# A change to a kernel

A Trainium2 kernel in raw Bass. Each change is traced through the code before it is run; then its result is given, and at the end why.

## The inputs

From the reference program:

~~~python
kernel_name = 'mk_conv_seq_d2_conv_nchw256_r2_a24d8c'
~~~

The reference program's inputs, by name, type and shape:

~~~text
x: float32 [8, 128, 32, 32]
L0_conv_theta_w: float32 [128, 128]
L0_conv_theta_b: float32 [128]
L0_conv_phi_w: float32 [128, 128]
L0_conv_phi_b: float32 [128]
L0_conv_g_w: float32 [128, 128]
L0_conv_g_b: float32 [128]
L0_conv_wz_w: float32 [128, 128]
L0_conv_wz_b: float32 [128]
L0_conv_w: float32 []
L1_conv_Wq: float32 [16, 128]
L1_conv_bq: float32 [16]
L1_conv_Wk: float32 [16, 128]
L1_conv_bk: float32 [16]
L1_conv_Wv: float32 [128, 128]
L1_conv_bv: float32 [128]
L1_conv_gamma: float32 []
L1_conv_Wf: float32 [128, 256]
L1_conv_bf: float32 [128]
~~~

## The kernel

This version passes the check below. Parts that the changes do not touch are left out, as marked.

~~~python
from contextlib import ExitStack
import concourse.bass as bass
from concourse import mybir
B, C, N, CK = 8, 128, 1024, 16
P = 128
HALF = N // 2
TPB = HALF // P
KT = N // P
CPB = 4
ROW = 32
KROWS = 3 * ROW
BLOCKS = []
# ... lines 13 to 100 stand in the diff
for _k in range(LAST_STEP):
    for _g in SCHEDULE[_k][0] + SCHEDULE[_k][1]:
# ... lines 103 to 110 stand in the diff
LOAD_X = {0: 1, 6: 2, **{LOOP_FROM + PERIOD * (i - 2) + 7: i + 1 for i in range(2, B - 1)}}
W_THETA, W_PHI, W_G, W_Z, W_F2, W_F1, W_V, W_Q = range(0, 8 * P, P)
W_K = W_Q + CK
W_COLS = 7 * P + 2 * CK
SPLIT_COLS = 5 * P
def build(nc, x, weights_t, columns, qk_bias, g_bias, gates, out):
    f32, f32r = mybir.dt.float32, mybir.dt.float32r
    ALU, ACT, AX = mybir.AluOpType, mybir.ActivationFunctionType, mybir.AxisListType
    with ExitStack() as ctx:
        def sb(name, shape, dt=f32):
            return ctx.enter_context(nc.sbuf_tensor(name, shape, dt))
# ... lines 122 to 138 stand in the diff
        keep = sb("keep", [P, 2])
        ident = sb("ident", [P, P])
        ones = sb("ones", [P, P])
        ones_r = sb("ones_r", [P, P], f32r)
        zero = sb("zero", [P, 1])
        warm = sb("warm", [P, 1])
        x_raw = sb("x_raw", [P, N])
        x_hi = sb("x_hi", [P, N], f32r)
        x_lo = sb("x_lo", [P, N], f32r)
        x_keep_0 = sb("x_keep_0", [P, N])
        x_keep = sb("x_keep", [P, N])
        theta_hi = sb("theta_hi", [P, N], f32r)
        theta_lo = sb("theta_lo", [P, N], f32r)
        phi_hi = sb("phi_hi", [P, N], f32r)
        phi_lo = sb("phi_lo", [P, N], f32r)
        proj_full = sb("proj_full", [P, 2, HALF])
        g_full = sb("g_full", [P, HALF])
        g_hi = sb("g_hi", [P, N], f32r)
        g_lo = sb("g_lo", [P, N], f32r)
        v_full = sb("v_full", [P, HALF])
        v_hi = sb("v_hi", [P, N], f32r)
        v_lo = sb("v_lo", [P, N], f32r)
        q_op = sb("q_op", [KROWS, N], f32r)
        k_op = sb("k_op", [KROWS, N], f32r)
        probs = sb("probs", [P, 2, N])
        pt_hi = sb("pt_hi", [P, 2, KT, HALF], f32r)
        pt_lo = sb("pt_lo", [P, 2, KT, HALF], f32r)
        neg_max = sb("neg_max", [P, 4])
        row_sum = sb("row_sum", [P, 4, TPB])
        r_inv = sb("r_inv", [P, 4, TPB])
        r_hi = sb("r_hi", [P, TPB], f32r)
        r_lo = sb("r_lo", [P, TPB])
        diag_hi = sb("diag_hi", [P, HALF], f32r)
        diag_lo = sb("diag_lo", [P, HALF], f32r)
        r_rows = sb("r_rows", [P, HALF])
        ut = sb("ut", [P, 2, HALF])
        y_full = sb("y_full", [P, HALF])
        y_hi = sb("y_hi", [P, HALF], f32r)
        y_lo = sb("y_lo", [P, HALF], f32r)
        z_full = sb("z_full", [P, HALF])
        z_hi = sb("z_hi", [P, N], f32r)
        z_lo = sb("z_lo", [P, N], f32r)
        f_part = sb("f_part", [P, N])
        o_sb = sb("o_sb", [P, N])
        def theta_of(b):
            return (v_hi, v_lo) if b == 0 else (theta_hi, theta_lo)
# ... lines 185 to 195 stand in the diff
        misc = ctx.enter_context(nc.psum_tensor("misc", [P, HALF], f32))
        weights_loaded = sem("weights_loaded")
        rest_loaded = sem("rest_loaded")
        small_loaded = sem("small_loaded")
        x_loaded = sem("x_loaded")
        ident_ready = sem("ident_ready")
        consts_ready = sem("consts_ready")
# ... lines 203 to 206 left out
        wqk_split = sem("wqk_split")
        setup_done = sem("setup_done")
        wv_split = sem("wv_split")
        x_split = sem("x_split")
        x_kept = sem("x_kept")
        scores_ready = sem("scores_ready")
# ... lines 213 to 216 left out
        pt_lo_ready = sem("pt_lo_ready")
# ... lines 218 to 220 left out
        misc_ready = sem("misc_ready")
        misc_drained = sem("misc_drained")
        op_hi_ready = sem("op_hi_ready")
        proj_split = sem("proj_split")
        first_ready = sem("first_ready")
        first_hi = sem("first_hi")
        x_first = [sem("x_first_0"), sem("x_first_1")]
        x_first_hi = sem("x_first_hi")
# ... lines 229 to 234 stand in the diff
        z_split = sem("z_split")
        out_ready = sem("out_ready")
        stored = [sem("stored_0"), sem("stored_1")]
        def units(k, it):
            return k + 1 + PERIOD * it
        def banks(k, bank, it):
            return 2 * k + bank + 1 + 2 * PERIOD * it
        def blocks(gb, it):
            return gb + 1 + (PERIOD // TPB) * it
        def chunks(gb, c, it):
            return CPB * gb + c + 1 + PERIOD * it
        def groups(group, it):
            n = ORDER[group]
            if not isinstance(it, int) and n < LOOP_GROUPS:
                kind, b, h = group
                n = max(n, ORDER[kind, b + 1, h] - GROUPS_PER_PERIOD)
            return n + 1 + GROUPS_PER_PERIOD * it
        def halves(b, h, it, each=1):
            return each * (2 * b + h + 1) + 2 * each * it
        def ops(kind, b, h, it):
            before = [g for g in ORDER if g[0] in ("q", "k") and ORDER[g] <= ORDER[(kind, b, h)]]
            return len(before) + 4 * it
        def projection(kind, b, h, it):
            return 8 * b + 4 * (kind == "phi") + 2 * h + 2 + 8 * it
        def out_count(gb, it):
            return sum(1 for n in range(gb + 1) if BLOCKS[n][0] == 1) + 2 * it
        def cols(h):
            return slice(h * HALF, (h + 1) * HALF)
        def f(ap):
            return ap.bitcast(f32)
        def steps(engine, emit):
            for k in range(LOOP_FROM):
                emit(k, 0)
            with engine.Fori(0, LOOP_TRIPS) as it:
                for k in range(LOOP_FROM, LOOP_FROM + PERIOD):
                    emit(k, it)
            for k in range(LOOP_TO, LAST_STEP):
                emit(k, 0)
        def slot(gb):
            layer, _, h = BLOCKS[gb]
            return 2 * layer + h
        def last_of_slot(gb):
            layer, b, h = BLOCKS[gb]
            return block_index(layer, b - 1, h) if b else gb - PERIOD // TPB
# ... lines 279 to 284 stand in the diff
        block = ctx.enter_context(nc.Block())
        @block.sync
# ... lines 287 to 296 stand in the diff
                    sp.wait_ge(x_kept, b + it)
                    sp.dma_start(x_raw[:, :], x[b + it]).then_inc(x_loaded, 16)
                gb = drained_block(k)
                if gb is not None and BLOCKS[gb][0] == 1:
                    _, b, h = BLOCKS[gb]
                    sp.wait_ge(out_ready, out_count(gb, it))
                    sp.dma_start(out[b + it, :, cols(h)], o_sb[:, cols(h)]).then_inc(stored[h], 16)
            steps(sp, emit)
            for h in range(2):
                sp.wait_ge(stored[h], 16 * B)
        @block.tensor
        def _(pe):
            def three(dst, hi_l, lo_l, hi_r, lo_r):
                nc.tensor.matmul(dst, hi_l, hi_r, start=True, stop=False)
                nc.tensor.matmul(dst, hi_l, lo_r, start=False, stop=False)
                return nc.tensor.matmul(dst, lo_l, hi_r, start=False, stop=True)
            def unit_scores(k, it):
                layer, b, h = BLOCKS[k // TPB]
# ... lines 315 to 325 stand in the diff
                        (t_hi, t_lo), (p_hi, p_lo) = theta_of(b), phi_of(b)
                        last = three(dst, t_hi[:, queries], t_lo[:, queries], p_hi[:, cols(half)], p_lo[:, cols(half)])
                    else:
                        q0 = h * HALF + t * P
                        last = nc.tensor.matmul(dst, q_of(b)[0:KROWS, q0:q0 + P], k_of(b)[0:KROWS, cols(half)],
                                                start=True, stop=True)
                last.then_inc(scores_ready, 1)
            def unit_transposes(k, it):
                pe.wait_ge(probs_ready, units(k, it))
                for bank in range(2):
                    if k >= 1:
                        pe.wait_ge(pt_lo_ready, banks(k - 1, bank, it))
                    for n in range(4 * bank, 4 * bank + 4):
                        last = nc.tensor.transpose(trans[:, n * P:(n + 1) * P], probs[:, k % 2, n * P:(n + 1) * P],
                                                   ident[:, :])
                    last.then_inc(trans_ready, 1)
# ... lines 342 to 358 stand in the diff
                if ORDER[group]:
                    pe.wait_ge(misc_drained, ORDER[group] + GROUPS_PER_PERIOD * it)
                if kind in ("theta", "phi"):
                    w0 = W_THETA if kind == "theta" else W_PHI
                    pe.wait_ge(x_split, 2 * (b + 1) + 2 * it)
                    last = three(misc[:, :], w_hi[:, w0:w0 + P], w_lo[:, w0:w0 + P], x_hi[:, cols(h)], x_lo[:, cols(h)])
# ... lines 365 to 377 stand in the diff
                        last = nc.tensor.transpose(misc[:, n * P:(n + 1) * P], ut[:, h, n * P:(n + 1) * P], ident[:, :])
                elif kind == "z":
                    pe.wait_ge(y_split, halves(b, h, it, 2))
                    last = three(misc[:, :], w_hi[:, W_Z:W_Z + P], w_lo[:, W_Z:W_Z + P], y_hi[:, :], y_lo[:, :])
                elif kind in ("q", "k"):
                    i = 0 if kind == "q" else 1
                    pe.wait_ge(z_split, halves(b, h, it, 2))
                    last = three(misc[0:KROWS, :], wqk_hi[:, i, :], wqk_lo[:, i, :], z_hi[:, cols(h)], z_lo[:, cols(h)])
                elif kind == "f":
                    last = three(misc[:, :], w_hi[:, W_F2:W_F2 + P], w_lo[:, W_F2:W_F2 + P],
                                 z_hi[:, cols(h)], z_lo[:, cols(h)])
                elif kind == "r":
                    pe.wait_ge(diag_ready, 2 * out_count(block_index(1, b, h), it))
# ... lines 391 to 399 stand in the diff
            for h in range(2):
                pe.wait_ge(x_split, h + 1)
                for i, w0 in enumerate((W_THETA, W_PHI)):
                    three(scores[:, i, cols(h)], w_hi[:, w0:w0 + P], w_lo[:, w0:w0 + P],
                          x_hi[:, cols(h)], x_lo[:, cols(h)]).then_inc(first_ready, 1)
            def emit(k, it):
                if 0 <= k < UNITS:
                    unit_scores(k, it)
# ... lines 408 to 416 stand in the diff
                    small(group, it)
                for gb in range(len(BLOCKS)):
                    for c in range(CPB):
                        if VALUE_STEPS[gb][c] == k:
                            value_chunk(gb, c, it)
                for group in after:
                    small(group, it)
                if 0 <= k - 1 < UNITS:
                    unit_transposes(k - 1, it)
            steps(pe, emit)
# ... lines 427 to 433 stand in the diff
                act.wait_ge(x_first[h], 16)
                nc.scalar.activation(x_hi[:, cols(h)], x_raw[:, cols(h)], ACT.Copy).then_inc(x_first_hi, 1)
            act.wait_ge(small_loaded, 64)
            for n, (h, i) in enumerate(((0, 0), (0, 1), (1, 0), (1, 1))):
                act.wait_ge(first_ready, n + 1)
                hi, _ = theta_of(0) if i == 0 else phi_of(0)
                nc.scalar.activation(hi[:, cols(h)], scores[:, i, cols(h)], ACT.Identity,
                                     bias=col[:, i:i + 1]).then_inc(first_hi, 1)
            def unit_exp(k, it):
                gb, t = divmod(k, TPB)
                act.wait_ge(max_ready, units(k, it))
                if k >= 2:
                    act.wait_ge(trans_ready, banks(k - 2, 1, it))
                if t == 0 and gb >= 5:
                    act.wait_ge(r_inv_ready, blocks(last_of_slot(gb), it))
                nc.scalar.activation(probs[:, k % 2, :], scores[:, k % 2, :], ACT.Exp, bias=neg_max[:, k % 4:k % 4 + 1],
                                     accum_out=row_sum[:, slot(gb), t:t + 1]).then_inc(probs_ready, 1)
            def unit_hi(k, it):
                gb, t = divmod(k, TPB)
                for bank in range(2):
                    act.wait_ge(trans_ready, banks(k, bank, it))
                    if t == 0 and bank == 0 and gb >= 2:
                        act.wait_ge(pv_done, chunks(gb - 2, CPB - 1, it))
                    nc.scalar.activation(pt_hi[:, gb % 2, 4 * bank:4 * bank + 4, t * P:(t + 1) * P],
                                         trans[:, cols(bank)].rearrange("p (n q) -> p n q", n=4),
# ... lines 459 to 467 stand in the diff
                        act.wait_ge(proj_split, projection(kind, b, h, it) - 4)
                    nc.scalar.activation(proj_full[:, h, :], misc[:, :], ACT.Identity,
                                         bias=col[:, c:c + 1]).then_inc(misc_drained, 1)
                elif kind in ("q", "k"):
                    dst, c = (q_of(b), 0) if kind == "q" else (k_of(b), 1)
# ... lines 473 to 482 stand in the diff
                act.wait_ge(x_split, 2 * b + 2 + 2 * it)
                if b >= 2:
                    act.wait_ge(misc_drained, groups(("z", b - 1, 1), it))
                dst = x_keep_0 if b == 0 else x_keep
                nc.scalar.activation(dst[:, :], x_raw[:, :], ACT.Identity, scale=keep[:, 0:1],
                                     bias=keep[:, 1:2]).then_inc(x_kept, 1)
            def emit(k, it):
                gb = drained_block(k)
                if gb is not None and BLOCKS[gb][0] == 0:
                    _, b, h = BLOCKS[gb]
                    act.wait_ge(pv_done, chunks(gb, CPB - 1, it))
                    if b > 0:
                        act.wait_ge(misc_ready, groups(("y", b - 1, h), it))
                    nc.scalar.activation(ut[:, h, :], accum[:, :], ACT.Copy).then_inc(accum_drained, 1)
                if 0 <= k - 2 < UNITS:
                    unit_hi(k - 2, it)
                if 0 <= k - 1 < UNITS:
                    unit_exp(k - 1, it)
                for group in SCHEDULE[k][0] + SCHEDULE[k][1]:
                    small(group, it)
# ... lines 503 to 508 left out
        def _(dve):
            nc.vector.memset(ones[:, :], 1.0).then_inc(consts_ready, 1)
            nc.vector.memset(ones_r[:, :].bitcast(f32), 1.0).then_inc(consts_ready, 1)
            nc.vector.memset(wqk[:, :, :, :], 0.0).then_inc(wqk_made, 1)
            dve.wait_ge(weights_loaded, 16)
            nc.vector.tensor_copy(w_hi[:, 0:2 * P], w_all[:, 0:2 * P]).then_inc(w_split, 1)
            dve.wait_ge(w_split, 1)
            nc.vector.tensor_tensor(w_lo[:, 0:2 * P], w_all[:, 0:2 * P], f(w_hi[:, 0:2 * P]),
                                    ALU.subtract).then_inc(w_split, 1)
            for h in range(2):
                dve.wait_ge(x_first_hi, h + 1)
                nc.vector.tensor_tensor(x_lo[:, cols(h)], x_raw[:, cols(h)], f(x_hi[:, cols(h)]),
                                        ALU.subtract).then_inc(x_split, 1)
            dve.wait_ge(small_loaded, 64)
            for n, (h, i) in enumerate(((0, 0), (0, 1), (1, 0), (1, 1))):
                dve.wait_ge(first_hi, n + 1)
                hi, lo = theta_of(0) if i == 0 else phi_of(0)
                nc.vector.scalar_tensor_tensor(lo[:, cols(h)], scores[:, i, cols(h)], col[:, i:i + 1], f(hi[:, cols(h)]),
                                               ALU.add, ALU.subtract).then_inc(proj_split, 2)
# ... lines 528 to 534 stand in the diff
                    for n in range(3):
                        nc.vector.tensor_scalar(wqk[:, i, n, 0:CK], w_all[:, w0:w0 + CK], scale, None,
                                                ALU.mult).then_inc(wqk_made, 1)
                dve.wait_ge(wqk_made, 7)
                flat = wqk[:, :, :, :].rearrange("p i n c -> p i (n c)")
                nc.vector.tensor_copy(wqk_hi[:, :, :], flat).then_inc(wqk_split, 1)
                dve.wait_ge(wqk_split, 1)
                nc.vector.tensor_tensor(wqk_lo[:, :, :], flat, f(wqk_hi[:, :, :]), ALU.subtract).then_inc(wqk_split, 1)
# ... lines 543 to 548 left out
            def unit_lo(k, it):
                gb, t = divmod(k, TPB)
                for bank in range(2):
                    dve.wait_ge(pt_hi_ready, banks(k, bank, it))
                    if t == 0 and bank == 0 and gb >= 2:
                        dve.wait_ge(pv_done, chunks(gb - 2, CPB - 1, it))
                    at = (slice(None), gb % 2, slice(4 * bank, 4 * bank + 4), slice(t * P, (t + 1) * P))
                    nc.vector.tensor_tensor(pt_lo[at], trans[:, cols(bank)].rearrange("p (n q) -> p n q", n=4),
                                            f(pt_hi[at]), ALU.subtract).then_inc(pt_lo_ready, 1)
            def small(group, it):
                kind, b, h = group
                if kind in ("theta", "phi", "f", "r"):
                    return
                if kind in ("q", "k"):
                    dve.wait_ge(op_hi_ready, ops(kind, b, h, it))
                    dst, c, r0 = (q_of(b), 0, ROW) if kind == "q" else (k_of(b), 1, 2 * ROW)
                    rows = slice(r0, r0 + ROW)
                    nc.vector.scalar_tensor_tensor(dst[rows, cols(h)], misc[rows, :], qk_b[rows, c:c + 1],
                                                   f(dst[rows, cols(h)]), ALU.add,
                                                   ALU.subtract).then_inc(misc_drained, 1)
                    return
# ... lines 570 to 583 stand in the diff
                    gb = block_index(0, b, h)
                    dve.wait_ge(r_inv_ready, blocks(gb, it))
                    nc.vector.tensor_tensor(y_full[:, :].rearrange("p (n c) -> p n c", n=4), four,
                                            r_inv[:, slot(gb), :].unsqueeze(2).broadcast_to([P, 4, P]),
                                            ALU.mult).then_inc(misc_drained, 1)
                elif kind == "z":
                    if 2 * b + h:
                        dve.wait_ge(z_split, halves(b, h, it, 2) - 2)
                    dve.wait_ge(x_kept, b + 1 + it)
                    keep_of = x_keep_0 if b == 0 else x_keep
# ... lines 594 to 607 stand in the diff
                    _, b, h = BLOCKS[gb]
                    dve.wait_ge(pv_done, chunks(gb, CPB - 1, it))
                    dve.wait_ge(misc_drained, groups(("r", b, h), it))
                    if b > 0:
                        dve.wait_ge(stored[h], 16 * b + 16 * it)
                    nc.vector.tensor_tensor(o_sb[:, cols(h)], accum[:, :], r_rows[:, :],
# ... lines 614 to 620 stand in the diff
                    dve.wait_ge(probs_ready, units(TPB * gb + TPB - 1, it))
# ... lines 622 to 630 stand in the diff
                for group in SCHEDULE[k][1]:
                    small(group, it)
            steps(dve, emit)
        @block.gpsimd
        def _(pool):
            nc.gpsimd.memset(zero[:, :], 0.0).then_inc(zero_ready, 1)
            nc.gpsimd.memset(ident[:, :], 0.0).then_inc(ident_ready, 1)
            pool.wait_ge(zero_ready, 1)
            def round_to(hi, full):
# ... lines 640 to 646 stand in the diff
            def parts(full, hi, lo, done, count):
                round_to(hi, full).then_inc(done, 1)
                pool.wait_ge(done, count - 1)
                nc.gpsimd.tensor_tensor(lo, full, f(hi), ALU.subtract).then_inc(done, 1)
            def small(group, it):
# ... lines 652 to 657 stand in the diff
                    parts(proj_full[:, h, :], hi[:, cols(h)], lo[:, cols(h)], proj_split, projection(kind, b, h, it))
                    return
                if kind == "g":
                    if b > 0:
# ... lines 662 to 668 stand in the diff
                    parts(v_full[:, :], hi[:, cols(h)], lo[:, cols(h)], v_split, halves(b, h, it, 2))
                elif kind == "y":
                    if 2 * b + h:
                        last = ("z", b, 0) if h else ("z", b - 1, 1)
                        pool.wait_ge(misc_ready, groups(last, it))
# ... lines 674 to 680 stand in the diff
                if k in SPLIT_X:
                    split_x(SPLIT_X[k], it)
                gb = summed_block(k - 1)
                if gb is not None and BLOCKS[gb][0] == 1:
                    _, b, h = BLOCKS[gb]
                    n = out_count(gb, 0)
                    pool.wait_ge(r_inv_ready, blocks(gb, it))
                    if n > 1 or not isinstance(it, int):
                        last = ORDER["r", b, 0] if h else ORDER["r", b - 1, 1] if b else ORDER["r", b, 1] - GROUPS_PER_PERIOD
                        pool.wait_ge(misc_ready, last + 1 + GROUPS_PER_PERIOD * it)
                    round_to(r_hi[:, :], r_inv[:, slot(gb), :]).then_inc(r_split, 1)
                    pool.wait_ge(r_split, 2 * n - 1 + 4 * it)
                    nc.gpsimd.tensor_tensor(r_lo[:, :], r_inv[:, slot(gb), :], f(r_hi[:, :]), ALU.subtract).then_inc(r_split, 1)
                    pool.wait_ge(r_split, 2 * n + 4 * it)
                    eye = ident[:, :].unsqueeze(1).broadcast_to([P, TPB, P])
                    for diag, r in ((diag_hi, f(r_hi[:, :])), (diag_lo, r_lo[:, :])):
                        nc.gpsimd.tensor_tensor(diag[:, :].rearrange("p (n q) -> p n q", n=TPB), eye,
                                                r.unsqueeze(2).broadcast_to([P, TPB, P]), ALU.mult).then_inc(diag_ready, 1)
                for group in SCHEDULE[k][0] + SCHEDULE[k][1]:
                    small(group, it)
# ... lines 701 to 703 left out
            rest = slice(2 * P, SPLIT_COLS)
            pool.wait_ge(rest_loaded, 16)
            nc.gpsimd.tensor_copy(w_hi[:, rest], w_all[:, rest]).then_inc(rest_split, 1)
            pool.wait_ge(rest_split, 1)
            nc.gpsimd.tensor_tensor(w_lo[:, rest], w_all[:, rest], f(w_hi[:, rest]), ALU.subtract).then_inc(rest_split, 1)
            pool.wait_ge(small_loaded, 64)
            nc.gpsimd.tensor_scalar(keep[:, 0:1], gate[:, 0:1], -1.0, 1.0, ALU.mult, ALU.add).then_inc(keep_made, 1)
            nc.gpsimd.tensor_tensor(keep[:, 1:2], gate[:, 0:1], col[:, 2:3], ALU.mult).then_inc(keep_made, 1)
            steps(pool, emit)
def kernel(x, L0_conv_theta_w, L0_conv_theta_b, L0_conv_phi_w, L0_conv_phi_b, L0_conv_g_w, L0_conv_g_b,
# ... lines 714 to 725 left out
    arrays = {
        "x": np.ascontiguousarray(a(x).reshape(B, C, N)),
        "weights_t": np.ascontiguousarray(np.concatenate(
# ... lines 729 to 743 left out
~~~

## The check

Each version is built for the chip and then run in the instruction-level simulator with its race detector on. The run must end, and the outputs must be finite and agree with the reference within bounds. A version can fail by a data race, a semaphore race, a deadlock, NaN or inf, wrong values, a read of memory that it has not written, or a refusal by the build. The simulator fills memory that was never written with NaN and refuses most reads of bytes that still belong to an earlier tile. The race detector takes semaphore waits and drains, with what follows from them, as order. Queue order serves between TensorE's matmuls and transposes, except in the row-tile case below; on another engine it does not order a compute instruction's write after an earlier compute instruction's read, whatever the distance. It also counts as data races, when nothing orders them, two engines on one PSUM bank and 32-partition quadrant, reads included; two matmuls from different row tiles of one tiling mode into one bank and quadrant; and two Pool instructions in which different Q7 cores both read or both write the same 16 partitions, the cores being counted from each operand's start partition. A wait on an engine's compute instruction covers its earlier compute instructions. Most reads of SBUF or PSUM bytes last written under another tensor's name are refused, padding included.

## Change 1, to the kernel above

~~~diff
--- before.py
+++ after.py
@@ -13,88 +13,108 @@
 for _i in range(B + 2):
     if _i < B:
         BLOCKS.append((0, _i, 0))
-    if 0 <= _i - 2:
-        BLOCKS.append((1, _i - 2, 1))
-    if _i < B:
-        BLOCKS.append((0, _i, 1))
+    _between = [(1, _i - 2, 1)] if 0 <= _i - 2 else []
+    _second = [(0, _i, 1)] if _i < B else []
+    BLOCKS += _second + _between if _i == B - 1 else _between + _second
     if 0 <= _i - 1 < B:
         BLOCKS.append((1, _i - 1, 0))
 UNITS = TPB * len(BLOCKS)
 PERIOD = 16
 LOOP_FROM, LOOP_TRIPS = 20, 5
 LOOP_TO = LOOP_FROM + PERIOD * LOOP_TRIPS
-LAST_STEP = UNITS + 4
+LAST_STEP = UNITS + 5
 def block_index(layer, b, h):
     return BLOCKS.index((layer, b, h))
 def _schedule():
     at = {k: ([], []) for k in range(LAST_STEP)}
     def put(k, when, *groups):
         at[k][when].extend(groups)
-    put(0, 0, ("g", 0, 0))
-    put(1, 0, ("g", 0, 1))
-    put(2, 0, ("setup", 0, 0))
+    put(0, 1, ("g", 0, 0), ("g", 0, 1))
+    put(1, 1, ("g", 0, 2), ("g", 0, 3))
     put(4, 1, ("theta", 1, 0))
     put(5, 1, ("theta", 1, 1))
     put(6, 1, ("phi", 1, 0))
     put(7, 0, ("phi", 1, 1))
     put(8, 0, ("y", 0, 0))
-    put(9, 0, ("z", 0, 0))
-    put(12, 0, ("g", 1, 0))
-    put(12, 1, ("y", 0, 1))
-    put(13, 0, ("g", 1, 1))
-    put(13, 1, ("z", 0, 1))
-    put(14, 0, ("k", 0, 0))
-    put(14, 1, ("k", 0, 1))
-    put(15, 0, ("q", 0, 0))
-    put(15, 1, ("f", 0, 0))
-    put(16, 0, ("q", 0, 1))
+    put(9, 1, ("z", 0, 0))
+    put(10, 0, ("setup", 0, 0))
+    put(10, 1, ("k", 0, 0))
+    put(11, 0, ("q", 0, 0))
+    put(11, 1, ("g", 1, 0))
+    put(12, 0, ("y", 0, 1))
+    put(12, 1, ("g", 1, 1))
+    put(13, 0, ("g", 1, 2))
+    put(13, 1, ("g", 1, 3))
+    put(14, 0, ("z", 0, 1))
+    put(14, 1, ("v", 0, 0))
+    put(15, 0, ("v", 0, 1))
+    put(15, 1, ("k", 0, 1))
+    put(16, 0, ("f", 0, 0))
     put(16, 1, ("theta", 2, 0))
     put(17, 0, ("theta", 2, 1))
     put(17, 1, ("phi", 2, 0))
-    put(18, 0, ("f", 0, 1))
-    put(18, 1, ("phi", 2, 1))
-    put(19, 0, ("v", 0, 0))
-    put(19, 1, ("v", 0, 1))
+    put(18, 0, ("phi", 2, 1))
+    put(18, 1, ("q", 0, 1))
+    put(19, 0, ("v", 0, 2))
+    put(19, 1, ("v", 0, 3))
     for i in range(2, B):
         k = LOOP_FROM + PERIOD * (i - 2)
         put(k, 0, ("y", i - 1, 0))
+        put(k, 1, ("f", i - 2, 1))
         put(k + 1, 1, ("z", i - 1, 0))
         put(k + 2, 0, ("g", i, 0))
         put(k + 2, 1, ("y", i - 1, 1))
-        put(k + 3, 1, ("g", i, 1))
+        put(k + 3, 0, ("g", i, 1))
+        put(k + 3, 1, ("g", i, 2))
+        put(k + 4, 0, ("g", i, 3))
         put(k + 4, 1, ("z", i - 1, 1))
         put(k + 5, 0, ("r", i - 2, 0))
+        if i == B - 1:
+            continue
         put(k + 6, 0, ("q", i - 1, 0))
         put(k + 7, 0, ("f", i - 1, 0))
         put(k + 7, 1, ("k", i - 1, 0))
         put(k + 8, 1, ("k", i - 1, 1))
         put(k + 9, 1, ("q", i - 1, 1))
         put(k + 10, 1, ("r", i - 2, 1))
-        if i + 1 < B:
-            put(k + 11, 1, ("theta", i + 1, 0))
-            put(k + 12, 1, ("theta", i + 1, 1))
-            put(k + 13, 0, ("phi", i + 1, 0))
-            put(k + 13, 1, ("phi", i + 1, 1))
-        put(k + 14, 1, ("v", i - 1, 0))
-        put(k + 15, 0, ("f", i - 1, 1))
-        put(k + 15, 1, ("v", i - 1, 1))
-    t = LOOP_FROM + PERIOD * (B - 2)
-    put(t - 1, 1, ("y", B - 1, 0))
-    put(t, 0, ("z", B - 1, 0))
-    put(t, 1, ("y", B - 1, 1))
-    put(t + 1, 0, ("k", B - 1, 0))
-    put(t + 1, 1, ("z", B - 1, 1))
-    put(t + 2, 0, ("q", B - 1, 0))
-    put(t + 2, 1, ("k", B - 1, 1))
-    put(t + 3, 0, ("r", B - 2, 0))
-    put(t + 3, 1, ("q", B - 1, 1))
-    put(t + 4, 0, ("v", B - 1, 0))
-    put(t + 4, 1, ("v", B - 1, 1))
-    put(t + 5, 1, ("f", B - 1, 0))
-    put(t + 6, 1, ("r", B - 2, 1))
-    put(t + 9, 0, ("f", B - 1, 1))
-    put(t + 11, 0, ("r", B - 1, 0))
-    put(t + 14, 1, ("r", B - 1, 1))
+        put(k + 11, 1, ("theta", i + 1, 0))
+        put(k + 12, 1, ("theta", i + 1, 1))
+        put(k + 13, 0, ("phi", i + 1, 0))
+        put(k + 13, 1, ("phi", i + 1, 1))
+        put(k + 14, 0, ("v", i - 1, 0))
+        put(k + 14, 1, ("v", i - 1, 1))
+        put(k + 15, 0, ("v", i - 1, 2))
+        put(k + 15, 1, ("v", i - 1, 3))
+    t = LOOP_FROM + PERIOD * (B - 3)
+    put(t + 7, 0, ("q", B - 2, 0))
+    put(t + 7, 1, ("k", B - 2, 0))
+    put(t + 8, 0, ("k", B - 2, 1))
+    put(t + 8, 1, ("v", B - 2, 0))
+    put(t + 9, 0, ("v", B - 2, 1))
+    put(t + 9, 1, ("v", B - 2, 2))
+    put(t + 10, 0, ("y", B - 1, 0))
+    put(t + 10, 1, ("v", B - 2, 3))
+    put(t + 11, 0, ("f", B - 2, 0))
+    put(t + 11, 1, ("z", B - 1, 0))
+    put(t + 12, 0, ("q", B - 2, 1))
+    put(t + 12, 1, ("f", B - 2, 1))
+    put(t + 13, 0, ("k", B - 1, 0))
+    put(t + 13, 1, ("q", B - 1, 0))
+    put(t + 14, 0, ("y", B - 1, 1))
+    put(t + 14, 1, ("r", B - 3, 1))
+    put(t + 15, 0, ("v", B - 1, 0))
+    put(t + 15, 1, ("z", B - 1, 1))
+    put(t + 16, 0, ("v", B - 1, 1))
+    put(t + 16, 1, ("f", B - 1, 0))
+    put(t + 17, 0, ("k", B - 1, 1))
+    put(t + 17, 1, ("q", B - 1, 1))
+    put(t + 18, 0, ("v", B - 1, 2))
+    put(t + 18, 1, ("v", B - 1, 3))
+    put(t + 19, 0, ("f", B - 1, 1))
+    put(t + 19, 1, ("r", B - 2, 0))
+    put(t + 23, 1, ("r", B - 2, 1))
+    put(t + 27, 1, ("r", B - 1, 0))
+    put(t + 30, 1, ("r", B - 1, 1))
     return at
 SCHEDULE = _schedule()
 ORDER = {}
@@ -103,8 +123,7 @@
         ORDER[_g] = len(ORDER)
 LOOP_GROUPS = sum(len(SCHEDULE[k][0] + SCHEDULE[k][1]) for k in range(LOOP_FROM))
 GROUPS_PER_PERIOD = sum(len(SCHEDULE[k][0] + SCHEDULE[k][1]) for k in range(LOOP_FROM, LOOP_FROM + PERIOD))
-HURRIED = {0: (6, 6, 7, 7), 1: (10, 10, 11, 11), 27: (114, 114, 115, 115), 28: (118, 118, 119, 119),
-           29: (122, 122, 123, 123), 30: (126, 126, 127, 127), 31: (130, 130, 130, 130)}
+HURRIED = {0: (6, 6, 7, 7), 1: (10, 10, 11, 11), 30: (126, 126, 127, 127), 31: (128, 128, 130, 131)}
 VALUE_STEPS = [HURRIED.get(gb, tuple(TPB * gb + 6 + c for c in range(CPB))) for gb in range(len(BLOCKS))]
 SPLIT_X = {2: 1, 15: 2, **{LOOP_FROM + PERIOD * (i - 2) + 9: i + 1 for i in range(2, B - 1)}}
 KEEP_X = {0: 0, 5: 1, **{LOOP_FROM + PERIOD * (i - 2) + 6: i for i in range(2, B)}}
@@ -122,17 +141,15 @@
         def sem(name):
             return ctx.enter_context(nc.semaphore(name))
         w_all = sb("w_all", [P, W_COLS])
-        w_hi = sb("w_hi", [P, SPLIT_COLS], f32r)
-        w_lo = sb("w_lo", [P, SPLIT_COLS], f32r)
+        w_parts = sb("w_parts", [P, 2, SPLIT_COLS], f32r)
+        w_hi, w_lo = w_parts[:, 0, :], w_parts[:, 1, :]
         wqk = sb("wqk", [P, 2, 3, ROW])
         wqk_hi = sb("wqk_hi", [P, 2, KROWS], f32r)
         wqk_lo = sb("wqk_lo", [P, 2, KROWS], f32r)
         wv = sb("wv", [P, P])
-        wv_hi = sb("wv_hi", [P, P], f32r)
-        wv_lo = sb("wv_lo", [P, P], f32r)
-        v_bias = sb("v_bias", [P, P])
+        wv_parts = sb("wv_parts", [P, 2, P], f32r)
+        f_bias = sb("f_bias", [P, 1])
         g_bias_rows = sb("g_bias_rows", [P, P])
-        bv_cols = sb("bv_cols", [P, P])
         col = sb("col", [P, 5])
         qk_b = sb("qk_b", [P, 2])
         gate = sb("gate", [P, 2])
@@ -185,11 +202,13 @@
         def phi_of(b):
             return (z_hi, z_lo) if b == 0 else (phi_hi, phi_lo)
         def q_of(b):
-            return theta_hi if b == B - 1 else q_op
+            return {B - 2: theta_lo, B - 1: theta_hi}.get(b, q_op)
         def k_of(b):
-            return phi_hi if b == B - 1 else k_op
+            return {B - 2: phi_lo, B - 1: phi_hi}.get(b, k_op)
         def v_of(b):
-            return (g_hi, g_lo) if b == B - 1 else (v_hi, v_lo)
+            return {B - 2: (x_hi, x_lo), B - 1: (g_hi, g_lo)}.get(b, (v_hi, v_lo))
+        def f_of(b):
+            return x_keep_0 if b == B - 2 else f_part
         scores = ctx.enter_context(nc.psum_tensor("scores", [P, 2, N], f32))
         trans = ctx.enter_context(nc.psum_tensor("trans", [P, N], f32))
         accum = ctx.enter_context(nc.psum_tensor("accum", [P, HALF], f32))
@@ -229,6 +248,8 @@
         r_split = sem("r_split")
         keep_made = sem("keep_made")
         diag_ready = sem("diag_ready")
+        g_biased = sem("g_biased")
+        v_copied = sem("v_copied")
         g_split = sem("g_split")
         v_split = sem("v_split")
         y_split = sem("y_split")
@@ -279,6 +300,10 @@
         def drained_block(k):
             ended = [gb for gb in range(len(BLOCKS)) if VALUE_STEPS[gb][-1] == k - 1]
             return ended[0] if ended else None
+        def value_quarter(kind, quarter):
+            full = (g_full if kind == "g" else v_full)[:, :].rearrange("p (q n c) -> p q n c", q=2, n=2)
+            main, cross = (misc[:, :].rearrange("p (n s c) -> p n s c", n=2, s=2)[:, :, s, :] for s in (0, 1))
+            return full[:, quarter % 2, :, :], main, cross
         def summed_block(k):
             gb, off = divmod(k - 5, TPB)
             return gb if off == 0 and 0 <= gb < len(BLOCKS) else None
@@ -287,10 +312,7 @@
         def _(sp):
             for h in range(2):
                 sp.dma_start(x_raw[:, cols(h)], x[0, :, cols(h)]).then_inc(x_first[h], 16)
-            sp.dma_start(col[:, :], columns).then_inc(small_loaded, 16)
-            sp.dma_start(qk_b[:, :], qk_bias).then_inc(small_loaded, 16)
-            sp.dma_start(gate[:, :], gates.partition_broadcast(P)).then_inc(small_loaded, 16)
-            sp.dma_start(g_bias_rows[:, :], g_bias.partition_broadcast(P)).then_inc(small_loaded, 16)
+            sp.dma_start(w_all[:, 2 * P:W_COLS], weights_t[:, 2 * P:W_COLS]).then_inc(rest_loaded, 16)
             def emit(k, it):
                 if k in LOAD_X:
                     b = LOAD_X[k]
@@ -315,11 +337,16 @@
                 t = k % TPB
                 if k >= 2:
                     pe.wait_ge(probs_ready, units(k - 2, it))
-                if t == 0 and layer == 0:
+                if k == 0:
+                    pe.wait_ge(proj_split, 6)
+                elif t == 0 and layer == 0:
                     pe.wait_ge(proj_split, projection("phi", b, 1, it))
                 if t == 0 and layer == 1:
-                    pe.wait_ge(misc_drained, groups(("q", b, 0) if h == 0 else ("q", b, 1), it))
+                    ops = [("q", b, h)] + [("k", b, 0), ("k", b, 1)]
+                    pe.wait_ge(misc_drained, groups(max(ops, key=ORDER.get), it))
                 for half in range(2):
+                    if k == 0 and half == 1:
+                        pe.wait_ge(proj_split, 8)
                     dst = scores[:, k % 2, cols(half)]
                     if layer == 0:
                         queries = slice(TPB * h + t, N, KT)
@@ -342,17 +369,26 @@
             def value_chunk(gb, c, it):
                 layer, b, h = BLOCKS[gb]
                 hi, lo = (g_hi, g_lo) if layer == 0 else v_of(b)
+                last_block = gb == len(BLOCKS) - 1
                 if c == 0:
-                    pe.wait_ge(pt_lo_ready, banks(TPB * gb + TPB - 1, 1, it))
+                    if not last_block:
+                        pe.wait_ge(pt_lo_ready, banks(TPB * gb + TPB - 1, 1, it))
                     pe.wait_ge(g_split if layer == 0 else v_split, halves(b, 1, it, 2))
                     if gb:
                         pe.wait_ge(accum_drained, blocks(gb - 1, it))
-                for n in range(2 * c, 2 * c + 2):
+                tiles, queries = range(2 * c, 2 * c + 2), slice(0, HALF)
+                if last_block:
+                    pair, part = divmod(c, 2)
+                    if part == 0:
+                        pe.wait_ge(pt_lo_ready, banks(TPB * gb + 2 * pair + 1, 1, it))
+                    tiles, queries = range(4 * part, 4 * part + 4), slice(pair * 2 * P, (pair + 1) * 2 * P)
+                dst = accum[:, queries]
+                for n in tiles:
                     tile = slice(n * P, (n + 1) * P)
-                    p_hi, p_lo = pt_hi[:, gb % 2, n, :], pt_lo[:, gb % 2, n, :]
-                    nc.tensor.matmul(accum[:, :], hi[:, tile], p_hi, start=(n == 0), stop=False)
-                    nc.tensor.matmul(accum[:, :], hi[:, tile], p_lo, start=False, stop=False)
-                    last = nc.tensor.matmul(accum[:, :], lo[:, tile], p_hi, start=False, stop=(n == KT - 1))
+                    p_hi, p_lo = pt_hi[:, gb % 2, n, queries], pt_lo[:, gb % 2, n, queries]
+                    nc.tensor.matmul(dst, hi[:, tile], p_hi, start=(n == 0), stop=False)
+                    nc.tensor.matmul(dst, hi[:, tile], p_lo, start=False, stop=False)
+                    last = nc.tensor.matmul(dst, lo[:, tile], p_hi, start=False, stop=(n == KT - 1))
                 last.then_inc(pv_done, 1)
             def small(group, it):
                 kind, b, h = group
@@ -365,13 +401,15 @@
                 elif kind in ("g", "v"):
                     if kind == "g":
                         pe.wait_ge(x_split, 2 * (b + 1) + 2 * it)
-                        m_hi, m_lo, r_h, r_l = x_hi, x_lo, w_hi[:, W_G:W_G + P], w_lo[:, W_G:W_G + P]
+                        m_hi, m_lo, w = x_hi, x_lo, w_parts[:, :, W_G:W_G + P]
                     else:
-                        pe.wait_ge(z_split, halves(b, h, it, 2))
-                        m_hi, m_lo, r_h, r_l = z_hi, z_lo, wv_hi[:, :], wv_lo[:, :]
-                    for n in range(4):
-                        tile = slice(h * HALF + n * P, h * HALF + (n + 1) * P)
-                        last = three(misc[:, n * P:(n + 1) * P], m_hi[:, tile], m_lo[:, tile], r_h, r_l)
+                        pe.wait_ge(z_split, halves(b, h // 2, it, 2))
+                        m_hi, m_lo, w = z_hi, z_lo, wv_parts[:, :, :]
+                    for n in range(2):
+                        tile = slice((2 * h + n) * P, (2 * h + n + 1) * P)
+                        c0 = 2 * n * P
+                        nc.tensor.matmul(misc[:, c0:c0 + 2 * P], m_hi[:, tile], w, start=True, stop=False)
+                        last = nc.tensor.matmul(misc[:, c0:c0 + P], m_lo[:, tile], w[:, 0, :], start=False, stop=True)
                 elif kind == "y":
                     pe.wait_ge(accum_drained, blocks(block_index(0, b, h), it))
                     for n in range(4):
@@ -391,9 +429,9 @@
                     nc.tensor.matmul(misc[:, :], ones_r[:, :], diag_hi[:, :], start=True, stop=False)
                     last = nc.tensor.matmul(misc[:, :], ones_r[:, :], diag_lo[:, :], start=False, stop=True)
                 else:
-                    pe.wait_ge(consts_ready, 4)
+                    pe.wait_ge(consts_ready, 3)
                     nc.tensor.matmul(misc[:, 0:P], w_all[:, W_V:W_V + P], w_all[:, W_F1:W_F1 + P], start=True, stop=True)
-                    last = nc.tensor.matmul(misc[:, P:2 * P], bv_cols[:, :], w_all[:, W_F1:W_F1 + P],
+                    last = nc.tensor.matmul(misc[:, P:P + 1], w_all[:, W_F1:W_F1 + P], col[:, 3:4],
                                             start=True, stop=True)
                 last.then_inc(misc_ready, 1)
             pe.wait_ge(w_split, 2)
@@ -408,9 +446,9 @@
                 if k == 0:
                     pe.wait_ge(rest_split, 2)
                     pe.wait_ge(ident_ready, 2)
+                if k == 10:
+                    pe.wait_ge(wqk_split, 2)
                 if k == 14:
-                    pe.wait_ge(wqk_split, 2)
-                if k == 19:
                     pe.wait_ge(wv_split, 2)
                 before, after = SCHEDULE[k]
                 for group in before:
@@ -427,7 +465,10 @@
         @block.scalar
         def _(act):
             act.dma_start(w_all[:, 0:2 * P], weights_t[:, 0:2 * P]).then_inc(weights_loaded, 16)
-            act.dma_start(w_all[:, 2 * P:W_COLS], weights_t[:, 2 * P:W_COLS]).then_inc(rest_loaded, 16)
+            act.dma_start(col[:, :], columns).then_inc(small_loaded, 16)
+            act.dma_start(qk_b[:, :], qk_bias).then_inc(small_loaded, 16)
+            act.dma_start(gate[:, :], gates.partition_broadcast(P)).then_inc(small_loaded, 16)
+            act.dma_start(g_bias_rows[:, :], g_bias.partition_broadcast(P)).then_inc(small_loaded, 16)
             act.wait_ge(consts_ready, 1)
             nc.scalar.activation(warm[:, :], ones[:, 0:1], ACT.Exp)
             for h in range(2):
@@ -459,9 +500,15 @@
                                          ACT.Copy).then_inc(pt_hi_ready, 1)
             def small(group, it):
                 kind, b, h = group
-                if kind not in ("theta", "phi", "q", "k", "f", "r"):
+                if kind not in ("theta", "phi", "v", "q", "k", "f", "r"):
                     return
                 act.wait_ge(misc_ready, groups(group, it))
+                if kind == "v":
+                    quarter, main, _ = value_quarter(kind, h)
+                    if 2 * b + h // 2 and h % 2 == 0:
+                        act.wait_ge(v_split, halves(b, h // 2, it, 2) - 2)
+                    nc.scalar.activation(quarter, main, ACT.Copy).then_inc(v_copied, 1)
+                    return
                 if kind in ("theta", "phi"):
                     c = 0 if kind == "theta" else 1
                     if projection(kind, b, h, 0) > 4:
@@ -473,10 +520,13 @@
                     nc.scalar.activation(dst[0:KROWS, cols(h)], misc[0:KROWS, :], ACT.Identity,
                                          bias=qk_b[0:KROWS, c:c + 1]).then_inc(op_hi_ready, 1)
                 elif kind == "f":
-                    if b > 0:
-                        act.wait_ge(out_ready, out_count(block_index(1, b - 1, h), it))
-                    nc.scalar.activation(f_part[:, cols(h)], misc[:, :], ACT.Identity,
-                                         bias=col[:, 4:5]).then_inc(misc_drained, 1)
+                    if b > 0 and b != B - 2:
+                        last = (1, b - 2 if b == B - 1 else b - 1, h)
+                        act.wait_ge(out_ready, out_count(block_index(*last), it))
+                    if (b, h) == (0, 0):
+                        act.wait_ge(setup_done, 1)
+                    nc.scalar.activation(f_of(b)[:, cols(h)], misc[:, :], ACT.Identity,
+                                         bias=f_bias[:, :]).then_inc(misc_drained, 1)
                 else:
                     nc.scalar.activation(r_rows[:, :], misc[:, :], ACT.Copy).then_inc(misc_drained, 1)
             def keep_x(b, it):
@@ -528,7 +578,6 @@
             def late_setup():
                 dve.wait_ge(rest_loaded, 16)
                 dve.wait_ge(consts_ready, 2)
-                nc.vector.tensor_scalar(bv_cols[:, :], ones[:, :], col[:, 3:4], None, ALU.mult).then_inc(consts_ready, 1)
                 nc.vector.tensor_scalar(qk_b[:, 0:1], qk_b[:, 0:1], CK ** -0.5, None, ALU.mult).then_inc(consts_ready, 1)
                 dve.wait_ge(wqk_made, 1)
                 for i, (w0, scale) in enumerate(((W_Q, CK ** -0.5), (W_K, 1.0))):
@@ -570,14 +619,16 @@
                 dve.wait_ge(misc_ready, groups(group, it))
                 four = misc[:, :].rearrange("p (n c) -> p n c", n=4)
                 if kind in ("g", "v"):
-                    full, bias, split = (g_full, g_bias_rows, g_split) if kind == "g" else (v_full, v_bias, v_split)
-                    if 2 * b + h:
-                        dve.wait_ge(split, halves(b, h, it, 2) - 2)
-                    if kind == "v" and (b, h) == (0, 0):
-                        dve.wait_ge(setup_done, 1)
-                    nc.vector.tensor_tensor(full[:, :].rearrange("p (n c) -> p n c", n=4), four,
-                                            bias[:, :].unsqueeze(1).broadcast_to([P, 4, P]),
-                                            ALU.add).then_inc(misc_drained, 1)
+                    quarter, main, cross = value_quarter(kind, h)
+                    if kind == "g":
+                        if 2 * b + h // 2 and h % 2 == 0:
+                            dve.wait_ge(g_split, halves(b, h // 2, it, 2) - 2)
+                        nc.vector.tensor_tensor(quarter, main, g_bias_rows[:, :].unsqueeze(1).broadcast_to([P, 2, P]),
+                                                ALU.add).then_inc(g_biased, 1)
+                        dve.wait_ge(g_biased, 4 * b + h + 1 + 4 * it)
+                    else:
+                        dve.wait_ge(v_copied, 4 * b + h + 1 + 4 * it)
+                    nc.vector.tensor_tensor(quarter, cross, quarter, ALU.add).then_inc(misc_drained, 1)
                 elif kind == "y":
                     if 2 * b + h:
                         dve.wait_ge(y_split, halves(b, h, it, 2) - 2)
@@ -594,14 +645,14 @@
                     nc.vector.scalar_tensor_tensor(z_full[:, :], misc[:, :], gate[:, 0:1], keep_of[:, cols(h)],
                                                    ALU.mult, ALU.add).then_inc(misc_drained, 1)
                 else:
-                    nc.vector.tensor_scalar(v_bias[:, :], misc[:, P:2 * P], gate[:, 1:2], None,
-                                            ALU.mult).then_inc(setup_done, 1)
+                    nc.vector.scalar_tensor_tensor(f_bias[:, :], misc[:, P:P + 1], gate[:, 1:2], col[:, 4:5],
+                                                   ALU.mult, ALU.add).then_inc(setup_done, 1)
                     nc.vector.tensor_scalar(wv[:, :], misc[:, 0:P], gate[:, 1:2], None,
                                             ALU.mult).then_inc(misc_drained, 1)
                     dve.wait_ge(misc_drained, groups(group, it))
-                    nc.vector.tensor_copy(wv_hi[:, :], wv[:, :]).then_inc(wv_split, 1)
+                    nc.vector.tensor_copy(wv_parts[:, 0, :], wv[:, :]).then_inc(wv_split, 1)
                     dve.wait_ge(wv_split, 1)
-                    nc.vector.tensor_tensor(wv_lo[:, :], wv[:, :], f(wv_hi[:, :]), ALU.subtract).then_inc(wv_split, 1)
+                    nc.vector.tensor_tensor(wv_parts[:, 1, :], wv[:, :], f(wv_parts[:, 0, :]), ALU.subtract).then_inc(wv_split, 1)
             def emit(k, it):
                 gb = drained_block(k)
                 if gb is not None and BLOCKS[gb][0] == 1:
@@ -614,7 +665,7 @@
                                             ALU.mult).then_inc(accum_drained, 1)
                     dve.wait_ge(accum_drained, blocks(gb, it))
                     dve.wait_ge(misc_drained, groups(("f", b, h), it))
-                    nc.vector.tensor_tensor(o_sb[:, cols(h)], o_sb[:, cols(h)], f_part[:, cols(h)],
+                    nc.vector.tensor_tensor(o_sb[:, cols(h)], o_sb[:, cols(h)], f_of(b)[:, cols(h)],
                                             ALU.add).then_inc(out_ready, 1)
                 gb = summed_block(k)
                 if gb is not None:
@@ -622,9 +673,9 @@
                     nc.vector.reciprocal(r_inv[:, slot(gb), :], row_sum[:, slot(gb), :]).then_inc(r_inv_ready, 1)
                 if 0 <= k - 2 < UNITS:
                     unit_lo(k - 2, it)
-                for n, group in enumerate(SCHEDULE[k][0]):
-                    if group[0] == "setup":
-                        late_setup()
+                if k == 2:
+                    late_setup()
+                for group in SCHEDULE[k][0]:
                     small(group, it)
                 if 0 <= k < UNITS:
                     unit_max(k, it)
@@ -640,7 +691,7 @@
                 return nc.gpsimd.tensor_tensor(hi, full, zero[:, :].broadcast_to([P, full.shape[1]]), ALU.add)
             def split_x(b, it):
                 pool.wait_ge(x_loaded, 16 * b + 16 * it)
-                pool.wait_ge(misc_ready, groups(("g", b - 1, 1), it))
+                pool.wait_ge(misc_ready, groups(("g", b - 1, 3), it))
                 round_to(x_hi[:, :], x_raw[:, :]).then_inc(x_split, 1)
                 pool.wait_ge(x_split, 2 * b + 1 + 2 * it)
                 nc.gpsimd.tensor_tensor(x_lo[:, :], x_raw[:, :], f(x_hi[:, :]), ALU.subtract).then_inc(x_split, 1)
@@ -652,6 +703,10 @@
                 kind, b, h = group
                 if kind not in ("theta", "phi", "g", "v", "y", "z"):
                     return
+                if kind in ("g", "v"):
+                    if h % 2 == 0:
+                        return
+                    h = h // 2
                 pool.wait_ge(misc_drained, groups(group, it))
                 if kind in ("theta", "phi"):
                     hi, lo = (theta_hi, theta_lo) if kind == "theta" else (phi_hi, phi_lo)
@@ -662,7 +717,7 @@
                         pool.wait_ge(pv_done, chunks(block_index(0, b - 1, 1), CPB - 1, it))
                     parts(g_full[:, :], g_hi[:, cols(h)], g_lo[:, cols(h)], g_split, halves(b, h, it, 2))
                 elif kind == "v":
-                    if b > 0:
+                    if b > 0 and b != B - 2:
                         last = (0, b, 1) if b == B - 1 else (1, b - 1, 1)
                         pool.wait_ge(pv_done, chunks(block_index(*last), CPB - 1, it))
                     hi, lo = v_of(b)
@@ -674,7 +729,7 @@
                     parts(y_full[:, :], y_hi[:, :], y_lo[:, :], y_split, halves(b, h, it, 2))
                 else:
                     if b > 0:
-                        last = ("f", b - 1, 1) if h else ("v", b - 1, 0)
+                        last = ("f", b - 1, 1) if h else ("v", b - 1, 1)
                         pool.wait_ge(misc_ready, groups(last, it))
                     parts(z_full[:, :], z_hi[:, cols(h)], z_lo[:, cols(h)], z_split, halves(b, h, it, 2))
             def emit(k, it):
~~~

### Trace

1. The hunks in order.
- BLOCKS: for `_i == B - 1`, (0,7,1) now comes before (1,5,1). LAST_STEP is 133.
- `_schedule`: g and v become quarters, f(i-2,1) moves to loop step k, and the tail is rewritten.
- HURRIED keeps blocks 0, 1, 30 and 31.
- Buffers: `w_parts` and `wv_parts` hold hi and lo side by side. `f_bias` replaces `v_bias` and `bv_cols`.
- Aliases: q(6), k(6), v(6), f(6) go to theta_lo, phi_lo, x_hi/x_lo, x_keep_0.
- Semaphores: `g_biased` and `v_copied` are new. `consts_ready` target goes from 4 to 3.
- DMAs move between SP and ACT.
- PE: split start wait, a layer-1 operand wait, last block in query pairs, fused 256-column g/v matmuls, [P,1] bias matmul.
- ACT copies v main. DVE adds cross parts. Pool acts on odd quarters.

2. Block numbers. Blocks 0..4 are as before. Base 5+4(i-2) gives (0,7,0)=25, (0,7,1)=26, (1,5,1)=27, (1,6,0)=28, (1,6,1)=29, (1,7,0)=30, (1,7,1)=31. UNITS=128. Block 31 ends its values at step 131, so its drain is at k=132, inside LAST_STEP.

3. Loop period. Body groups are y, f, z, g, y, g, g, g, z, r, q, f, k, k, q, r, four theta/phi and four v: 24. i=6 at k=84 has the same 24 and i=7 starts at k=100=LOOP_TO. The `misc` counts stay periodic, and each group still gives one `misc_drained`.

4. Start. `queries = slice(TPB * h + t, N, KT)` spans both theta halves. The split semaphore gets +2 for theta0, phi0, theta1, phi1, so 6 covers both theta halves and phi half 0, and 8 adds phi half 1. Unit 0 writes the `scores[:, 0]` banks, which held theta and are drained at 6. Unit 1 follows the wait for 8.

5. Constants. `consts_ready` gets ones, ones_r and the scaled qk_b: 3, matching `pe.wait_ge(consts_ready, 3)`. DVE waited on `small_loaded` 64 and `rest_loaded` before the third, so `col[:, 3:4]` and `w_all` are covered. The matmul gives sum_k F1[k,m]*bv[k], one value per output channel. Softmax rows sum to 1, so adding it after normalisation is the same maths. `act.wait_ge(setup_done, 1)` guards the first read.

6. Fused g/v. For n=0, columns 0:256 get hi·hi and hi·lo with start, then 0:128 gets lo·hi without start. For n=1 the start clears the bank's bits but not its data, and n=0 is already complete, so nothing is lost. The Trainium skill (PSUM) says `first_mm` clears bits only. Columns 128:256 never see a `stop`, which the skill calls without observable effect. The moving operand is [128,2,128], 256 elements for 256 output columns.

7. Do DVE operands break the one-PSUM-input rule? `tensor_tensor(quarter, cross, quarter, ...)` has cross in PSUM and quarter in SBUF. The g add has main in PSUM and bias rows in SBUF. Both are legal.

8. Counts. g(2,h) in the loop waits `g_biased` 8+h+1+4it, v(1,h) waits `v_copied` 4+h+1+4it. The ACT read of `misc` for v precedes the DVE read through `v_copied`, so the two engines do not meet in the bank. Reuse of v_full: the even quarter waits `v_split` halves-2; at v(0,2) that is 2, posted by Pool after v(0,1). The odd quarter follows behind that wait. g(0,2) likewise waits `g_split` 2 from Pool's step 0.

9. The loop body has f(0,1) with static b=0, so `if b > 0 and b != B - 2` drops the `out_ready` wait for it≥1. Can f(1,1) at step 36 overwrite f_part while DVE reads it for (1,0,1) at step 34? PE issues f only after `misc_drained` of y(2,0), which DVE posts at step 36, after its step-34 add. A wait on an engine's compute instruction covers its earlier compute instructions, and `misc_ready` carries that to ACT. Ordered.

10. Aliases. theta_lo is read by block 26's last scores, unit 107, at step 107. q(6,0) and k(6,0) are also in step 107, after `unit_scores` on PE, so `misc_ready` orders ACT's write. x_hi is last read by g(7,3) at 104, while v(6,1) is split at 109. x_keep_0 was last read by z(0,1), long drained through the `misc` chain. g_hi for v(7) waits `pv_done` of block 26, chunks 110..113, and the write is at 116. Each closes.

11. Layer-1 score waits. The max of q(b,h), k(b,0), k(b,1): block 4 at step 16 needs k(0,1) from step 15; 28 at 112 needs k(6,1) from 108; 29 at 116 needs q(6,1) from 112; 30 at 120 needs k(7,1) from 117; 31 at 124 needs q(7,1) from 117. No cycle.

12. Normaliser. Blocks 27, 28, 29, 30, 31 get diag at 114, 118, 122, 126, 130 and r at 114, 119, 123, 127, 130. Drains are at 118, 122, 126, 128, 132. r_rows reuse: before r(6,0) PE's block-28 chunk at 118 waited for `accum_drained` of 27. Likewise 122 before 123, 126 before 127, 128 before 130. f(7,1) at 119 waits the output of (1,5,1), made at 118.

13. Last block. c=0,1 cover query columns 0:256 with tiles 0..7 and wait units up to 125; c=2,3 cover 256:512 and wait unit 127. unit_lo(127) is at step 129, before step 130. The second start clears bits while the first pair's data is complete.

14. z(1,0) names v(0,1) in its `misc_ready` wait, and f(0,0) at 16 also reads z cols(0). Pool's `misc_drained` wait for z(1,0) implies every earlier PE group finished. z(7,0) at 111 follows f(6,0), and z(7,1) waits f(6,1).

15. Setup order. PE waits wqk at 10 before k(0,0), and wv at 14 before v(0,0) in the after list. DVE made wqk at step 2 and wv at 10. Pool's split_x(1) at step 2 waits g(0,3), issued at step 1. Nothing waits on itself.

16. No fault is found. The riskiest access is the unguarded loop f write, closed by `pe.wait_ge(misc_drained, ORDER[group] + GROUPS_PER_PERIOD * it)`. What stays open is the builder's view of the three-dimensional moving operand and the missing stop. A pass is forecast.

Verdict before the run: it passes the check (chance of passing: 79 in 100).

### Result

The version passed the check.

## Why change 1 passed

A near version failed with a data race:

~~~text
RaceCondition: Single-core race (core 0)
WRITE(k_op) without proper synchronization with prior op READ(k_op) which is PE instruction #367, but this WRITE is only synchronized with PE instructions through #357.
Prior Instruction I-594 :  PE Matmult out=[dt.float32@scores_set+512:[[2048, 128], [1, 512]]] in=[dt.float32r@k_op_set+512:[[1024, 96], [1, 512]], dt.float32r@q_op_set:[[1024, 96], [1, 128]]] start_tensor_calc=True stop_tensor_calc=True tile_size=(128, 128) tile_position=(0, 0)  update:S[scores_ready]++1
[cut]
~~~

From that version to this one:

~~~diff
--- before.py
+++ after.py
@@ -23,5 +23,5 @@
 LOOP_FROM, LOOP_TRIPS = 20, 5
 LOOP_TO = LOOP_FROM + PERIOD * LOOP_TRIPS
-LAST_STEP = UNITS + 4
+LAST_STEP = UNITS + 5
 def block_index(layer, b, h):
     return BLOCKS.index((layer, b, h))
@@ -343,5 +343,6 @@
                     pe.wait_ge(proj_split, projection("phi", b, 1, it))
                 if t == 0 and layer == 1:
-                    pe.wait_ge(misc_drained, groups(("q", b, 0) if h == 0 else ("q", b, 1), it))
+                    ops = [("q", b, h)] + [("k", b, 0), ("k", b, 1)]
+                    pe.wait_ge(misc_drained, groups(max(ops, key=ORDER.get), it))
                 for half in range(2):
                     if k == 0 and half == 1:
~~~

The tightest place is unit 16, the first scores of block 4, (1,0,0). The new order puts `("k", 0, 0)` in step 10, `("q", 0, 0)` in step 11 and `("k", 0, 1)` in step 15. Unit 16 reads both halves of `k_op`. The next `misc` group, `("f", 0, 0)`, is issued on PE after `unit_scores(16)`, so its drain wait comes too late to help. `groups(max(ops, key=ORDER.get), it)` selects k(0,1).

The near version waited for q(0,0) alone. Its message names a PE read of `k_op_set+512` with `q_op_set` columns 0 to 127, into `scores_set+512`. That fits unit 16, half 1. The unsynchronised writer is not identified; it is likely the write of k(0,1) by ACT or DVE. The old schedule had q(0,0) after both k groups, so the same q wait covered them there.

The rule, from the check and the message, is that a compute instruction's write needs a synchronised order with another engine's earlier read of the same bytes. Here the read also needs the written value first.

The near version's `LAST_STEP = UNITS + 4` is 132, so steps end at 131, while block 31 drains at 132. SP's last `stored[1]` wait would then lack an increment, from the code; the effect of that line alone was not run. `UNITS + 5` supplies step 132.

On a chip. No chip run of this version is shown, and a pass in the simulator leaves that open.

The trace in hindsight. The forecast was right. Step 11 decided it: "Block 4 at step 16 needs k(0,1) from step 15", with the maximum of the three operand groups taken. Step 2 closed the other difference by placing the final drain at 132, below 133. Step 16 named the loop write of `f_part` as riskiest and did not single out the operand wait that the near version lacked, though step 11 had closed it. The pass settles its two open doubts for the build and simulator: the three-dimensional moving operand and the missing stop.

To carry over. When operand groups are reordered, check that the consumer waits for the latest of all groups it reads, because a wait on one fixed group may have covered the others only through the old order. When the last value step moves, check that the step loop still reaches its drain.
